# Two layers: attention with routed experts, then oscillator memory with channel mixing

A Trainium2 kernel in raw Bass, and a series of changes to it. Each change is traced through the code, then its result is given.

The kernel processes 16 batches through two layers, and each call of `step(a, b)` runs the first layer of batch `a` beside the second layer of batch `b`, which is one behind. The sync queue moves data, the tensor engine runs the matmuls and transposes, and the scalar, vector and Pool engines share the elementwise work. First-layer matmuls fill the two halves of the PSUM tensor `ring`, with `pa` for statistics, attention values and the expert sum, while `pb`, `pb_k` and `pb_v` serve the second layer. Every kind of result has a semaphore that counts `PER[name]` increments per batch, and `need(eng, name, b, k)` waits for `b * PER[name] + k`. Slots such as `prob` (three), `gsc`, `sig` and `upc` (two each) are reused under those waits.

## The inputs

The reference program's inputs, by name, type and shape:

~~~text
L0_attn_x: float32 [16, 256, 128]
L0_attn_Wqkv: float32 [128, 384]
L0_attn_bqkv: float32 [384]
L0_attn_Wout: float32 [128, 128]
L0_attn_bout: float32 [128]
L0_attn_rel_emb: float32 [511, 8]
L0_ffn_router_w: float32 [128, 16]
L0_ffn_router_b: float32 [16]
L0_ffn_gate_up_proj: float32 [16, 128, 256]
L0_ffn_gate_up_bias: float32 [16, 256]
L0_ffn_down_proj: float32 [16, 128, 128]
L0_ffn_down_bias: float32 [16, 128]
L0_c: float32 [16, 128]
L0_wmod: float32 [128, 768]
L1_attn_Wk: float32 [128, 1024]
L1_attn_Wv: float32 [128, 1024]
L1_attn_Wo: float32 [1024, 128]
L1_attn_gate: float32 [16, 2]
L1_attn_freqs: float32 [16, 64]
L1_ffn_W_r: float32 [128, 128]
L1_ffn_W_k: float32 [128, 128]
L1_ffn_W_v: float32 [128, 128]
L1_ffn_mu_r: float32 [128]
L1_ffn_mu_k: float32 [128]
L1_c: float32 [16, 128]
L1_wmod: float32 [128, 768]
~~~

## The kernel

This version passes the check below. Parts that the changes do not touch are left out, as marked.

~~~python
from contextlib import ExitStack
import concourse.bass as bass
from concourse import mybir
F32 = mybir.dt.float32
BF16 = mybir.dt.bfloat16
I32 = mybir.dt.int32
ALU = mybir.AluOpType
ACT = mybir.ActivationFunctionType
AX_X = mybir.AxisListType.X
P = 128
B = 16
L = 256
D = 128
NT = L // P
H = 16
DH = D // H
E = 16
TOPK = 4
HD = 1024
CT = HD // P
CC = 4
ST = 8
NPT = 3
EPS = 1e-5
ALPHA, LIMIT = 1.702, 7.0
TWO_PI = 6.283185307179586
TWO_PI_IN = 6.283185
PI_IN = 3.1415925
MAGIC = 12582912.0
C1, C2, C3 = 6.28125, 0.0019350051879882812, 3.0199159819567e-07
BIG = 3.0e38
PER = dict(
    x_in=16, xt_ps=1, xt=1, mean1=1, cent1=1, sq1=1, var1=1, veps1=1, rstd1=1, rbc1=1, norm1=1, h1=1,
    qk_ps=1, v_ps=1, q_sb=1, k_sb=1, v_sb=NT, part0=1, rest0=1, part1=1, part2=1, qk_rows=16 * 18,
    s_ps=ST, s_max=ST, neg=1, mp0=1, mr0=1, mp1=1, mp2=1, m_ps=1, m_sb=1, m_rows=16,
    st_ps=ST, prob=ST, pv=ST, den=1, o_sb=NT, ot_ps=1, ot_sb=1, y_ps=1, ya=1, x1=1,
    mean2=1, cent2=1, sq2=1, var2=1, veps2=1, rstd2=1, rbc2=1, norm2=1, h2=1,
    lg_ps=1, lg=1, top8=NT, shift=1, repl=NT, ex=1, exm=NT, esum=1, rsum=1, sc=1,
    sp0=1, sr0=1, sp1=1, sp2=1, sct_ps=1, sctf=1, sctb=1, bc_ps=4, bc=4,
    gu_ps=8, gc=8, sig=8, gsc=8, upc=8, gl=8, act=8, dn=8, y2=1, x2=1, mod_a=1,
    mod_b=1, mean3=1, cent3=1, sq3=1, var3=1, veps3=1, rstd3=1, rbc3=1, norm3=1, h3=1,
    k_ps=CC, v2_ps=CC, turn=CC, frac=CC, sin=CC, fabs=CC, cos=CC, vpos=2 * CC, vas=2 * CC,
    in1=CC, in2=CC, in3=CC, in4=CC, cu1=CC, cu2=CC, cu3=CC, cu4=CC,
    pr1=CC, pr2=CC, pr3=CC, pr4=CC, sum12=CC, sum34=CC, wo=CC, yv=1, x3=1,
    mean4=1, cent4=1, sq4=1, var4=1, veps4=1, rstd4=1, rbc4=1, norm4=1, h4=1,
    dif=1, xr=1, xk=1, rk_ps=1, rsig=1, krel=1, ksq=1, vv_ps=1, rv=1, x4=1, xo_ps=1, xo=1, out=16,
)
def build(nc, x, Wqkv, bqkv, Wout, bout, rel_emb, router_w, router_b, gup, gub, down, downb, c0, wmod0,
          Wk, Wv, Wo, gate, freqs, W_r, W_k, W_v, mu_r, mu_k, c1, wmod1, out):
    with ExitStack() as ctx:
        def sb(name, shape, dt=F32):
            return ctx.enter_context(nc.sbuf_tensor(name, shape, dt))
# ... lines 53 to 166 left out
        ring = ctx.enter_context(nc.psum_tensor("ring", [P, 2, 1024], F32))
        pa = ctx.enter_context(nc.psum_tensor("pa", [P, 512], F32))
        pb_k = ctx.enter_context(nc.psum_tensor("pb_k", [P, 512], F32))
        pb_v = ctx.enter_context(nc.psum_tensor("pb_v", [P, 512], F32))
        pb = ctx.enter_context(nc.psum_tensor("pb", [P, 512], F32))
        pv_ps = pa[:, 0:NT * H * (DH + 1)].rearrange("p (n h d) -> p n h d", n=NT, h=H)
        S = {name: ctx.enter_context(nc.semaphore(name)) for name in PER}
        def setup_sem(name):
            return ctx.enter_context(nc.semaphore("set_" + name))
        ld_w, ld_mod, ld_gu, ld_bias, ld_small, ld_rows = (
            setup_sem(n) for n in ("ld_w", "ld_mod", "ld_gu", "ld_bias", "ld_small", "ld_rows"))
        c_zero, c_pool, c_act, c_pe, c_dve, c_split, c_fill = (
            setup_sem(n) for n in ("zero", "pool", "act", "pe", "dve", "split", "fill"))
        N_W, N_SMALL = 9, 27
        def need(eng, name, b, k):
            v = b * PER[name] + k
            if not isinstance(v, int) or v > 0:
                eng.wait_ge(S[name], v)
        block = ctx.enter_context(nc.Block())
        @block.sync
        def _(sp):
            sp.dma_start(c_in[:, 0, :], c0).then_inc(ld_mod, 16)
            sp.dma_start(c_in[:, 1, :], c1).then_inc(ld_mod, 16)
            sp.dma_start(wmod[:, 0, :], wmod0).then_inc(ld_mod, 16)
            sp.dma_start(wmod[:, 1, :], wmod1).then_inc(ld_mod, 16)
# ... lines 192 to 197 left out
            for n, w in enumerate((W_r, W_k, W_v)):
                sp.dma_start(ffn_raw[:, n, :], w).then_inc(ld_w, 16)
            sp.dma_start(sc_all[:, :, :], gup.rearrange("e h f -> h e f")).then_inc(ld_gu, 16)
            sp.dma_start(wdown[:, :, :], down.rearrange("e i h -> i e h")).then_inc(ld_gu, 16)
            sp.wait_ge(c_split, 5)
            sp.wait_ge(c_zero, 1)
            for n in range(3):
                sp.dma_start(bias_rows[n:n + 1, :, :, :].rearrange("p e g f -> p e (g f)"),
                             bp[:, n, :]).then_inc(ld_rows, 16)
            def load_x(b):
                sp.wait_ge(ld_gu, 32)
                need(sp, "xt_ps", b, 0)
                src = x[bass.ds(b, 1)] if not isinstance(b, int) else x[b:b + 1]
                sp.dma_start(x_in[:, :, :], src.rearrange("a (n p) f -> p (a n) f", p=P)).then_inc(S["x_in"], 16)
            def spread(b):
                sp.wait_ge(ld_gu, 32)
                need(sp, "part2", b, 1)
                need(sp, "den", b, 0)
                for a in range(3):
                    for c in range(3):
                        r = (a * 3 + c) * DH
                        for rows, n, m in ((q_rows, 0, a), (k_rows, 1, c)):
                            sp.dma_start(rows[r:r + DH, :, :],
                                         qk_part[:, m, n, :]).then_inc(S["qk_rows"], 16)
            def spread_max(b):
                need(sp, "m_sb", b, 1)
                sp.dma_start(q_rows[72:75, :, :], m_sb[:, :]).then_inc(S["m_rows"], 16)
            def store(b):
                sp.wait_ge(ld_gu, 32)
                need(sp, "xo", b, 1)
                dst = out[bass.ds(b, 1)] if not isinstance(b, int) else out[b:b + 1]
                sp.dma_start(dst.rearrange("a (n p) f -> p (a n) f", p=P), xo[:, :, :]).then_inc(S["out"], 16)
            def step(a, b):
                if a is not None:
                    load_x(a)
                    spread(a)
                    spread_max(a)
                if b is not None:
                    store(b)
# ... lines 237 to 239 left out
        def _(pool):
# ... lines 241 to 251 left out
            pool.iota(t_int[:, :], pattern=[[1, L]], base=0, channel_multiplier=0).then_inc(c_pool, 1)
            pool.wait_ge(ld_gu, 32)
            pool.tensor_copy(wgu[:, :, 0, :], sc_all[:, :, 0:L:2]).then_inc(c_pool, 1)
            pool.tensor_copy(wgu[:, :, 1, :], sc_all[:, :, 1:L:2]).then_inc(c_pool, 1)
            pool.wait_ge(c_dve, DVE_TRIG + 1)
            pool.tensor_tensor(inv_s[:, :], t_next[:, :], mhalf_w[:, :], ALU.pow).then_inc(c_pool, 1)
            def deviation(b, n, v, r):
                need(pool, "veps" + n, b, 1)
                pool.tensor_tensor(r[:, :], v[:, :], mhalf[:, 0:NT], ALU.pow).then_inc(S["rstd" + n], 1)
            def rest_q(b):
                need(pool, "part0", b, 1)
                need(pool, "q_sb", b, 1)
                need(pool, "k_sb", b, 1)
                pool.tensor_tensor(qk[:, :, :], qk[:, :, :], qk_part[:, 0, :, :], ALU.subtract).then_inc(S["rest0"], 1)
                need(pool, "part1", b, 1)
                need(pool, "rest0", b, 1)
                pool.tensor_tensor(qk_part[:, 2, :, :], qk[:, :, :], qk_part[:, 1, :, :], ALU.subtract).then_inc(S["part2"], 1)
            def residual1(b):
                need(pool, "ya", b, 1)
                need(pool, "xt", b, 1)
                need(pool, "x2", b, 0)
                pool.tensor_tensor(x1[:, :], xt[:, :], ya[:, :], ALU.add).then_inc(S["x1"], 1)
            def expert_pair(b, n):
                sca = sc_all[:, 2 * n:2 * n + 2, :].rearrange("p e t -> p (e t)")
                if n % 2 == 0:
                    need(pool, "bc", b, n // 2 + 1)
                need(pool, "sig", b, n + 1)
                pool.tensor_tensor(gsc[:, n % 2, :], gsc[:, n % 2, :], sca, ALU.mult).then_inc(S["gsc"], 1)
                need(pool, "gsc", b, n + 1)
                pool.tensor_tensor(gsc[:, n % 2, :], sig[:, n % 2, :], gsc[:, n % 2, :], ALU.mult).then_inc(S["gl"], 1)
                need(pool, "upc", b, n + 1)
                need(pool, "gl", b, n + 1)
                pool.tensor_tensor(upc[:, n % 2, :], upc[:, n % 2, :], gsc[:, n % 2, :], ALU.mult).then_inc(S["act"], 1)
            def memory_in(b, c):
                h = c % 2
                need(pool, "vpos", b, 2 * c + 2)
                need(pool, "wo", b, c - 1)
                pool.tensor_tensor(prod[:, h, 0, :], vpos[:, :],
                                   cos_r[:, 2 * c:2 * c + 2, :].rearrange("p k t -> p (k t)"), ALU.mult).then_inc(S["in1"], 1)
                pool.tensor_tensor(prod[:, h, 1, :], vpos[:, :],
                                   sin_r[:, 2 * c:2 * c + 2, :].rearrange("p k t -> p (k t)"), ALU.mult).then_inc(S["in2"], 1)
            def memory_out(b, c):
                h = c % 2
                for n, t in ((0, cos_r), (1, sin_r)):
                    need(pool, "cu" + str(n + 1), b, c + 1)
                    pool.tensor_tensor(prod[:, h, n, :], prod[:, h, n, :],
                                       t[:, 2 * c:2 * c + 2, :].rearrange("p k t -> p (k t)"), ALU.mult).then_inc(S["pr" + str(n + 1)], 1)
                need(pool, "pr1", b, c + 1)
                need(pool, "pr2", b, c + 1)
                pool.tensor_tensor(prod[:, h, 0, :], prod[:, h, 0, :], prod[:, h, 1, :], ALU.add).then_inc(S["sum12"], 1)
            def step(a, b):
                if a is not None:
                    deviation(a, "1", veps, rstd)
                    rest_q(a)
                if b is not None:
                    deviation(b, "3", vepsb, rstdb)
                    memory_in(b, 0)
                    memory_in(b, 1)
                    memory_out(b, 0)
                    memory_out(b, 1)
                    memory_in(b, 2)
                if a is not None:
                    residual1(a)
                    deviation(a, "2", veps, rstd)
                if b is not None:
                    memory_in(b, 3)
                    memory_out(b, 2)
                    memory_out(b, 3)
                    deviation(b, "4", vepsb, rstdb)
                if a is not None:
                    for n in range(8):
                        expert_pair(a, n)
            run(pool, step)
        @block.tensor
        def _(pe):
            mm = nc.tensor.matmul
            tr = nc.tensor.transpose
            pe.wait_ge(c_pool, 5)
            pe.wait_ge(c_dve, 1)
            for l in range(2):
                last = tr(pa[:, l * B:(l + 1) * B], c_in[:, l, :], ident[0:B, 0:B])
            last.then_inc(c_pe, 1)
            pe.wait_ge(c_dve, 2)
            for l in range(2):
                for k in range(6):
# ... lines 337 to 342 left out
            last.then_inc(c_pe, 1)
            pe.wait_ge(c_dve, 3)
            for n in range(NT):
                last = tr(pb_v[:, n * P:(n + 1) * P], rel_rep[:, n, :, :].rearrange("p d h -> p (d h)"), ident[:, :])
            last.then_inc(c_pe, 1)
            pe.wait_ge(c_dve, DVE_SETUP)
            def stats(b, n, src, src_sem, ps, free, sqt, rs):
                need(pe, src_sem, b, 1)
# ... lines 351 to 357 left out
                              stop=True, skip_group_check=True)
                last.then_inc(S["var" + n], 1)
                need(pe, "rstd" + n, b, 1)
                for t in range(NT):
                    last = mm(ps[:, L + t * P:L + (t + 1) * P], lhsT=rs[:, t:t + 1].to_broadcast([P, P]), rhs=ident[:, :],
                              start=True, stop=True, skip_group_check=True)
                last.then_inc(S["rbc" + n], 1)
            def turn_x(b):
                need(pe, "x_in", b, 16)
                need(pe, "gc", b, 0)
                need(pe, "upc", b, 0)
                for n in range(NT):
                    last = tr(ring[:, 0, n * P:(n + 1) * P], x_in[:, n, :], ident[:, :])
                last.then_inc(S["xt_ps"], 1)
            def project(b):
                need(pe, "h1", b, 1)
                for n in range(2):
                    last = mm(ring[:, 1, n * L:(n + 1) * L], lhsT=wqk[:, n, :, :].rearrange("p d h -> p (d h)"), rhs=ht[:, :],
                              start=True, stop=True, skip_group_check=True)
                last.then_inc(S["qk_ps"], 1)
                for n in range(NT):
                    last = mm(ring[:, 1, 512 + n * D:512 + (n + 1) * D], lhsT=ht[:, n * P:(n + 1) * P],
                              rhs=wqkv[:, 2 * D:3 * D], start=True, stop=True, skip_group_check=True)
                last.then_inc(S["v_ps"], 1)
            def scores(b, n):
# ... lines 383 to 388 left out
                    need(pe, "v_sb", b, NT)
                if n >= 2:
                    need(pe, "s_max", b, n - 1)
                for j in range(4):
                    h = 4 * (n % 4) + j
                    last = mm(ring[:, n % 2, j * L:(j + 1) * L], lhsT=q_rows[0:72, h, (n // 4) * P:(n // 4 + 1) * P],
                              rhs=k_rows[0:72, h, :], start=True, stop=True, skip_group_check=True)
                last.then_inc(S["s_ps"], 1)
            def turn_max(b):
                pe.wait_ge(c_dve, DVE_SETUP)
                need(pe, "mp2", b, 1)
                for n in range(NT):
                    last = tr(ring[0:3 * H, 0, :].bitcast(BF16)[:, n * P:(n + 1) * P],
                              mpart[:, n, :, :].rearrange("p a h -> p (a h)"), identb[:, :])
                last.then_inc(S["m_ps"], 1)
            def scores_t(b, n):
                if n == 0:
                    need(pe, "m_rows", b, 16)
                    need(pe, "s_max", b, ST)
                if n == 1:
                    need(pe, "m_sb", b, 1)
                if n >= 2:
                    need(pe, "prob", b, n - 1)
                for j in range(4):
                    h = 2 * n + j // 2
                    last = mm(ring[:, (n + 1) % 2, j * L:(j + 1) * L], lhsT=k_rows[0:75, h, (j % 2) * P:(j % 2 + 1) * P],
                              rhs=q_rows[0:75, h, :], start=True, stop=True, skip_group_check=True)
                last.then_inc(S["st_ps"], 1)
            def values(b, n):
                if n == 0:
                    need(pe, "norm1", b, 1)
                need(pe, "prob", b, n + 1)
                for i in range(2):
                    for q in range(NT):
                        for k in range(NT):
                            last = mm(pv_ps[:, q, 2 * n + i, :], lhsT=prob[:, n % NPT, i, k, q * P:(q + 1) * P],
                                      rhs=vt[:, k, 2 * n + i, :], start=(k == 0), stop=(k == NT - 1), skip_group_check=True)
                last.then_inc(S["pv"], 1)
            def attn_out(b):
                need(pe, "o_sb", b, NT)
                need(pe, "prob", b, ST)
                for n in range(NT):
                    last = tr(ring[:, 1, n * P:(n + 1) * P], o_tok[:, n, :, :].rearrange("p h d -> p (h d)"), ident[:, :])
                last.then_inc(S["ot_ps"], 1)
                need(pe, "ot_sb", b, 1)
                mm(ring[:, 0, 0:L], lhsT=wout[:, :], rhs=o_t[:, :], start=True, stop=True,
                   skip_group_check=True).then_inc(S["y_ps"], 1)
            def router(b):
                need(pe, "h2", b, 1)
                for n in range(NT):
                    last = mm(ring[:, 1, n * E:(n + 1) * E], lhsT=ht[:, n * P:(n + 1) * P], rhs=wrout[:, :],
                              start=True, stop=True, skip_group_check=True)
                last.then_inc(S["lg_ps"], 1)
            def turn_scores(b):
                need(pe, "sp2", b, 1)
                need(pe, "sc", b, 1)
                need(pe, "ya", b, 1)
                for n in range(NT):
                    tr(ring[:, 0, n * P:(n + 1) * P], sc[:, n, :], ident[:, :])
                for n in range(NT):
                    last = tr(ring[:, 0, 512:1024].bitcast(BF16)[:, n * P:(n + 1) * P], sc_part[:, n, :], identb[:, :])
                last.then_inc(S["sct_ps"], 1)
            def broadcast(b, n):
                if n == 0:
                    need(pe, "sctb", b, 1)
                    need(pe, "lg", b, 1)
                if n == 1:
                    need(pe, "sctf", b, 1)
                if n >= 2:
                    need(pe, "bc", b, n - 1)
                for j in range(4):
                    last = mm(ring[:, (n + 1) % 2, j * L:(j + 1) * L], lhsT=sel[:, 4 * n + j, :], rhs=sctb[:, :],
                              start=True, stop=True, skip_group_check=True)
                last.then_inc(S["bc_ps"], 1)
            def gate_up(b, n):
                if n < 2:
                    need(pe, "bc", b, n + 3)
                else:
                    need(pe, "gc", b, n - 1)
                    need(pe, "upc", b, n - 1)
                for g in range(2):
                    for j in range(2):
                        o = ring[:, (n + 1) % 2, g * 512 + j * L:g * 512 + (j + 1) * L]
                        mm(o, lhsT=bias_rows[:, 2 * n + j, g, :], rhs=ones_b[:, :], start=True, stop=False, skip_group_check=True)
                        last = mm(o, lhsT=wgu[:, 2 * n + j, g, :], rhs=ht[:, :], start=False, stop=True, skip_group_check=True)
                last.then_inc(S["gu_ps"], 1)
            def down_bias(b):
                need(pe, "norm2", b, 1)
                need(pe, "sctf", b, 1)
                mm(pa[:, 0:L], lhsT=dbias[:, :], rhs=sct[:, :], start=True, stop=False, skip_group_check=True)
            def down_pair(b, n):
                need(pe, "act", b, n + 1)
                for j in range(2):
                    last = mm(pa[:, 0:L], lhsT=wdown[:, 2 * n + j, :], rhs=upc[:, n % 2, j * L:(j + 1) * L],
                              start=False, stop=(n == 7 and j == 1), skip_group_check=True)
                last.then_inc(S["dn"], 1)
            def phases(b, c):
                if c == 0:
# ... lines 487 to 516 left out
            def channel_mix(b):
# ... lines 518 to 532 left out
                last.then_inc(S["xo_ps"], 1)
            def step(a, b):
                if a is not None:
                    turn_x(a)
                    stats(a, "1", xt[:, :], "xt", pa, (("y2", 0),), sq, rstd)
                    project(a)
                if b is not None:
                    stats(b, "3", xb[:, :], "mod_b", pb, (("norm4", 0),), sqb, rstdb)
                    phases(b, 0)
                if a is not None:
                    for n in range(ST):
                        scores(a, n)
                    turn_max(a)
                if b is not None:
                    phases(b, 1)
                    memory_wo(b, 0)
                if a is not None:
                    for n in range(ST):
                        scores_t(a, n)
                        if n:
                            values(a, n - 1)
                    values(a, ST - 1)
                if b is not None:
                    phases(b, 2)
                    memory_wo(b, 1)
                if a is not None:
                    attn_out(a)
                    stats(a, "2", x1[:, :], "x1", pa, (("den", 1), ("o_sb", NT)), sq, rstd)
                    router(a)
                if b is not None:
                    phases(b, 3)
                    memory_wo(b, 2)
                    memory_wo(b, 3)
                    stats(b, "4", x3[:, :], "x3", pb, (("yv", 1),), sqb, rstdb)
                if a is not None:
                    turn_scores(a)
                    for n in range(4):
                        broadcast(a, n)
                    down_bias(a)
                    for n in range(8):
                        gate_up(a, n)
                        if n:
                            down_pair(a, n - 1)
                    down_pair(a, 7)
                if b is not None:
                    channel_mix(b)
            run(pe, step)
        @block.scalar
        def _(act):
# ... lines 582 to 601 left out
            act.wait_ge(ld_mod, 64)
            af(c_sig[:, :, :], c_in[:, :, :], ACT.Sigmoid).then_inc(c_act, 1)
            act.wait_ge(c_dve, DVE_TRIG)
            ang = prod[:, 0, :, :].rearrange("p a b -> p (a b)")
            tmp = prod[:, 1, :, :].rearrange("p a b -> p (a b)")
            af(sin_r[:, :, :].rearrange("p k t -> p (k t)"), ang, ACT.Sin).then_inc(c_act, 1)
            af(tmp, ang, ACT.Abs).then_inc(c_act, 1)
            act.wait_ge(c_act, 3)
            af(cos_r[:, :, :].rearrange("p k t -> p (k t)"), tmp, ACT.Sin, scale=-1.0, bias=half_pi[:, 0:1]).then_inc(c_act, 1)
            act.wait_ge(c_dve, DVE_SETUP)
            def square(b, n, c, s):
                need(act, "cent" + n, b, 1)
                af(s[:, :], c[:, :], ACT.Square).then_inc(S["sq" + n], 1)
            def modulate(b, n, src, dst, mod, k):
                need(act, "norm" + n, b, 1)
                af(dst, src[:, :], ACT.Identity, scale=mod[:, k + 1:k + 2], bias=mod[:, k:k + 1]).then_inc(S["h" + n], 1)
            def head(b):
                square(b, "1", cent, sq)
                need(act, "dn", b, 0)
                need(act, "mod_a", b, 1)
                modulate(b, "1", cent, ht[:, :], mod_a, 0)
            def part(b):
                need(act, "q_sb", b, 1)
                need(act, "k_sb", b, 1)
                need(act, "qk_rows", b, 0)
                af(qk_part[:, 0, :, :], qk[:, :, :], ACT.Copy).then_inc(S["part0"], 1)
                need(act, "rest0", b, 1)
                af(qk_part[:, 1, :, :], qk[:, :, :], ACT.Copy).then_inc(S["part1"], 1)
            def copy_max(b):
                need(act, "m_ps", b, 1)
                need(act, "m_rows", b, 0)
                af(m_sb[:, :], ring[0:3 * H, 0, :].bitcast(BF16)[:, 0:L], ACT.Copy).then_inc(S["m_sb"], 1)
            def exps(b, n):
                need(act, "st_ps", b, n + 1)
                if n < NPT:
                    need(act, "pv", b, 0)
                else:
                    need(act, "pv", b, n - NPT + 1)
                af(prob[:, n % NPT, :, :, :].rearrange("p i k q -> p (i k q)"), ring[:, (n + 1) % 2, :],
                   ACT.Exp).then_inc(S["prob"], 1)
            def attn_tail(b):
                need(act, "ot_ps", b, 1)
                need(act, "y_ps", b, 0)
                af(o_t[:, :], ring[:, 1, 0:L], ACT.Copy).then_inc(S["ot_sb"], 1)
                need(act, "y_ps", b, 1)
                need(act, "x1", b, 0)
                af(ya[:, :], ring[:, 0, 0:L], ACT.Identity, scale=mod_a[:, 2:3], bias=mod_a[:, 12:13]).then_inc(S["ya"], 1)
                square(b, "2", cent, sq)
                modulate(b, "2", cent, ht[:, :], mod_a, 3)
            def route(b):
                need(act, "shift", b, 1)
                need(act, "exm", b, 0)
                af(ex[:, :, :], lsh[:, :, :], ACT.Exp).then_inc(S["ex"], 1)
                need(act, "sct_ps", b, 1)
                need(act, "bc_ps", b, 0)
                af(sctb[:, :], ring[:, 0, 512:1024].bitcast(BF16)[:, 0:L], ACT.Copy).then_inc(S["sctb"], 1)
                need(act, "dn", b, 0)
                af(sct[:, :], ring[:, 0, 0:L], ACT.Copy).then_inc(S["sctf"], 1)
                for n in range(4):
                    need(act, "bc_ps", b, n + 1)
                    need(act, "gsc", b, 0)
                    af(sc_all[:, 4 * n:4 * n + 4, :].rearrange("p e t -> p (e t)"), ring[:, (n + 1) % 2, :],
                       ACT.Copy).then_inc(S["bc"], 1)
            def sigmoid(b, n):
                need(act, "gc", b, n + 1)
                need(act, "gl", b, n - 1)
                af(sig[:, n % 2, :], gsc[:, n % 2, :], ACT.Sigmoid, scale=ALPHA).then_inc(S["sig"], 1)
            def head_b(b):
                square(b, "3", centb, sqb)
                need(act, "dif", b, 0)
                need(act, "xr", b, 0)
                need(act, "xk", b, 0)
                modulate(b, "3", centb, hb[:, 1:L + 1], mod_b, 6)
            def phase(b, c):
                h = c % 2
                need(act, "k_ps", b, c + 1)
                need(act, "frac", b, c)
                af(turn[:, :], pb_k[:, :], ACT.Identity, bias=magic[:, 0:1]).then_inc(S["turn"], 1)
                need(act, "v2_ps", b, c + 1)
                need(act, "in1", b, c)
                need(act, "in2", b, c)
                for j in range(2):
                    af(vpos[:, j * L:(j + 1) * L], pb_v[:, j * L:(j + 1) * L], ACT.Copy,
                       scale=gcol[:, 0, 2 * c + j:2 * c + j + 1]).then_inc(S["vpos"], 1)
                need(act, "in3", b, c)
                need(act, "in4", b, c)
                for j in range(2):
                    af(vas[:, j * L:(j + 1) * L], pb_v[:, j * L:(j + 1) * L], ACT.Copy,
                       scale=gcol[:, 1, 2 * c + j:2 * c + j + 1]).then_inc(S["vas"], 1)
                need(act, "frac", b, c + 1)
                need(act, "pr4", b, c - 1)
                need(act, "in4", b, c - 1)
                af(sin_t[:, h, :, 1:L + 1], frac[:, h, :].rearrange("p (k t) -> p k t", k=2), ACT.Sin,
                   scale=-TWO_PI_IN).then_inc(S["sin"], 1)
                need(act, "cos", b, c)
                af(fabs[:, :], frac[:, h, :], ACT.Abs).then_inc(S["fabs"], 1)
                need(act, "fabs", b, c + 1)
                need(act, "pr3", b, c - 1)
                need(act, "in3", b, c - 1)
                af(cos_t[:, h, :, 1:L + 1], fabs[:, :].rearrange("p (k t) -> p k t", k=2), ACT.Sin,
                   scale=-TWO_PI_IN, bias=half_pi[:, 0:1]).then_inc(S["cos"], 1)
            def mix(b):
                square(b, "4", centb, sqb)
                modulate(b, "4", centb, hb[:, 1:L + 1], mod_b, 9)
            def mix_out(b):
                need(act, "rk_ps", b, 1)
                need(act, "rv", b, 0)
                af(rsig[:, :], pb_k[:, 0:L], ACT.Sigmoid).then_inc(S["rsig"], 1)
                need(act, "ksq", b, 0)
                af(ksq[:, :], pb_k[:, L:2 * L], ACT.Relu).then_inc(S["krel"], 1)
                need(act, "krel", b, 1)
                need(act, "vv_ps", b, 0)
                af(ksq[:, :], ksq[:, :], ACT.Square).then_inc(S["ksq"], 1)
                need(act, "xo_ps", b, 1)
                need(act, "out", b, 0)
                af(xo[:, :, :].rearrange("p n f -> p (n f)"), pb_v[:, L:2 * L], ACT.Copy).then_inc(S["xo"], 1)
            def step(a, b):
                if a is not None:
                    head(a)
                    part(a)
                if b is not None:
                    head_b(b)
                    phase(b, 0)
                    phase(b, 1)
                if a is not None:
                    copy_max(a)
                    for n in range(ST):
                        exps(a, n)
                if b is not None:
                    phase(b, 2)
                if a is not None:
                    attn_tail(a)
                if b is not None:
                    phase(b, 3)
                    mix(b)
                if a is not None:
                    route(a)
                    for n in range(8):
                        sigmoid(a, n)
                if b is not None:
                    mix_out(b)
            run(act, step)
        @block.vector
        def _(dve):
# ... lines 746 to 749 left out
            def done(ins, wait=True):
                count[0] += 1
                ins.then_inc(c_dve, 1)
                if wait:
                    dve.wait_ge(c_dve, count[0])
            dve.memset(mean_w[:, :], 1.0 / D)
            dve.memset(ones_b[:, :], 1.0)
# ... lines 757 to 827 left out
            def centre(b, n, src, dst, ps):
                need(dve, "mean" + n, b, 1)
                other, same = {"1": ("h2", 0), "2": ("h1", 1), "3": ("h4", 0), "4": ("h3", 1)}[n]
                need(dve, other, b, same)
                tt(dst[:, :], src[:, :], ps[:, 0:L], ALU.subtract).then_inc(S["cent" + n], 1)
            def scale(b, n, c, v, ps):
                need(dve, "var" + n, b, 1)
                ts(v[:, :], ps[:, L:L + NT], EPS, None, ALU.add).then_inc(S["veps" + n], 1)
                need(dve, "rbc" + n, b, 1)
                tt(c[:, :], c[:, :], ps[:, L:2 * L], ALU.mult).then_inc(S["norm" + n], 1)
            def at_batch(t, b):
                return t[:, :, b:b + 1] if isinstance(b, int) else t[:, :, bass.ds(b, 1)]
            def head(b):
                need(dve, "xt_ps", b, 1)
                need(dve, "x1", b, 0)
                nc.vector.tensor_copy(xt[:, :], ring[:, 0, 0:L]).then_inc(S["xt"], 1)
                need(dve, "xt", b, 1)
                need(dve, "x2", b, 0)
                nc.vector.tensor_copy(mod_a[:, :].rearrange("p (k a) -> p k a", a=1), at_batch(mods, b)).then_inc(S["mod_a"], 1)
                centre(b, "1", xt, cent, pa)
                scale(b, "1", cent, veps, pa)
            def project(b):
                need(dve, "qk_ps", b, 1)
                need(dve, "part2", b, 0)
                ts(qk[:, 0, :], ring[:, 1, 0:L], bcol[:, 0:1], float(DH) ** -0.5, ALU.add, ALU.mult).then_inc(S["q_sb"], 1)
                tt(qk[:, 1, :], ring[:, 1, L:2 * L], relb[:, :], ALU.add).then_inc(S["k_sb"], 1)
                need(dve, "v_ps", b, 1)
                need(dve, "pv", b, 0)
                for n in range(NT):
                    tt(vt[:, n, :, 0:DH], ring[:, 1, 512 + n * D:512 + (n + 1) * D].rearrange("p (h d) -> p h d", d=DH),
                       vbias[:, :].rearrange("p (h d) -> p h d", d=DH), ALU.add).then_inc(S["v_sb"], 1)
            def maxima(b, n):
                need(dve, "s_ps", b, n + 1)
                nc.vector.tensor_reduce(smax[:, n // 4, 4 * (n % 4):4 * (n % 4) + 4],
                                        ring[:, n % 2, :].rearrange("p (h k) -> p h k", h=4), AX_X, ALU.max).then_inc(S["s_max"], 1)
            def split_max(b):
                need(dve, "s_max", b, ST)
                ts(negm[:, :, :], smax[:, :, :], -1.0, None, ALU.mult).then_inc(S["neg"], 1)
                need(dve, "neg", b, 1)
                nc.vector.tensor_copy(mpart[:, :, 0, :], negm[:, :, :]).then_inc(S["mp0"], 1)
# ... lines 868 to 873 left out
            def attn_norm(b):
                need(dve, "pv", b, ST)
                nc.vector.reciprocal(rden[:, :, :], pv_ps[:, :, :, DH]).then_inc(S["den"], 1)
                need(dve, "den", b, 1)
                need(dve, "ot_ps", b, 0)
                for n in range(NT):
                    tt(o_tok[:, n, :, :], pv_ps[:, n, :, 0:DH],
                       rden[:, n, :].rearrange("p (h a) -> p h a", a=1).to_broadcast([P, H, DH]), ALU.mult).then_inc(S["o_sb"], 1)
            def norm2(b):
                centre(b, "2", x1, cent, pa)
                scale(b, "2", cent, veps, pa)
            def route(b):
                need(dve, "lg_ps", b, 1)
                rb = rbias[:, :].rearrange("p (a e) -> p a e", a=1).to_broadcast([P, NT, E])
                tt(lg[:, :, TOPK:], ring[:, 1, 0:NT * E].rearrange("p (n e) -> p n e", e=E), rb, ALU.add).then_inc(S["lg"], 1)
                dve.wait_ge(c_dve, DVE_SETUP)
                need(dve, "lg", b, 1)
                for n in range(NT):
                    nc.vector.max(top8[:, n, :], lg[:, n, :]).then_inc(S["top8"], 1)
                need(dve, "top8", b, NT)
                tt(lsh[:, :, :], lg[:, :, TOPK:], top8[:, :, 4:5].to_broadcast([P, NT, E]), ALU.subtract).then_inc(S["shift"], 1)
                for n in range(NT):
                    nc.vector.match_replace(out=repl[:, n, :], in_to_replace=top8[:, n, :], in_values=lg[:, n, :],
                                            imm_value=-BIG).then_inc(S["repl"], 1)
                need(dve, "repl", b, NT)
# ... lines 899 to 912 left out
                need(dve, "sp0", b, 1)
                tt(srest[:, :, :], sc[:, :, 0:E], sc_part[:, :, 0:E], ALU.subtract).then_inc(S["sr0"], 1)
                need(dve, "sr0", b, 1)
                nc.vector.tensor_copy(sc_part[:, :, E:2 * E], srest[:, :, :]).then_inc(S["sp1"], 1)
                need(dve, "sp1", b, 1)
                tt(sc_part[:, :, 2 * E:3 * E], srest[:, :, :], sc_part[:, :, E:2 * E], ALU.subtract).then_inc(S["sp2"], 1)
            def expert_pair(b, n):
                need(dve, "gu_ps", b, n + 1)
                need(dve, "act", b, n - 1)
                ts(gsc[:, n % 2, :], ring[:, (n + 1) % 2, 0:512], LIMIT, None, ALU.min).then_inc(S["gc"], 1)
                need(dve, "dn", b, n - 1)
                ts(upc[:, n % 2, :], ring[:, (n + 1) % 2, 512:1024], LIMIT + 1.0, 1.0 - LIMIT, ALU.min,
                   ALU.max).then_inc(S["upc"], 1)
            def experts_out(b):
                need(dve, "dn", b, 8)
                ts(ya[:, :], pa[:, 0:L], mod_a[:, 5:6], None, ALU.mult).then_inc(S["y2"], 1)
                need(dve, "y2", b, 1)
                need(dve, "mod_b", b, 0)
                tt(x2[:, :], x1[:, :], ya[:, :], ALU.add).then_inc(S["x2"], 1)
            def head_b(b):
                need(dve, "x2", b, 1)
                nc.vector.tensor_copy(mod_b[:, :].rearrange("p (k a) -> p k a", a=1), at_batch(mods, b))
                nc.vector.tensor_copy(xb[:, :], x2[:, :]).then_inc(S["mod_b"], 1)
                need(dve, "mod_b", b, 1)
                centre(b, "3", xb, centb, pb)
                scale(b, "3", centb, vepsb, pb)
            def memory_a(b, c):
                h = c % 2
                need(dve, "turn", b, c + 1)
                need(dve, "fabs", b, c - 1)
                stt(out=frac[:, h, :], in0=turn[:, :], scalar=MAGIC, in1=pb_k[:, :], op0=ALU.subtract,
                    op1=ALU.subtract).then_inc(S["frac"], 1)
# ... lines 945 to 967 left out
            def memory_end(b):
                need(dve, "wo", b, CC)
                stt(out=dif[:, :], in0=pb[:, 0:L], scalar=mod_b[:, 8:9], in1=inv_s[:, :], op0=ALU.mult,
                    op1=ALU.mult).then_inc(S["yv"], 1)
                need(dve, "yv", b, 1)
                tt(x3[:, :], xb[:, :], dif[:, :], ALU.add).then_inc(S["x3"], 1)
            def mix(b):
                centre(b, "4", x3, centb, pb)
                scale(b, "4", centb, vepsb, pb)
            def mix_in(b):
                need(dve, "h4", b, 1)
                tt(dif[:, :], hb[:, 1:L + 1], hb[:, 0:L], ALU.subtract).then_inc(S["dif"], 1)
                need(dve, "dif", b, 1)
                need(dve, "rk_ps", b, 0)
                stt(out=xr[:, :], in0=dif[:, :], scalar=mu[:, 0:1], in1=hb[:, 0:L], op0=ALU.mult, op1=ALU.add).then_inc(S["xr"], 1)
                stt(out=xk[:, :], in0=dif[:, :], scalar=mu[:, 1:2], in1=hb[:, 0:L], op0=ALU.mult, op1=ALU.add).then_inc(S["xk"], 1)
            def mix_out(b):
                need(dve, "vv_ps", b, 1)
                need(dve, "rsig", b, 1)
                stt(out=xr[:, :], in0=pb_v[:, 0:L], scalar=mod_b[:, 11:12], in1=rsig[:, :], op0=ALU.mult,
                    op1=ALU.mult).then_inc(S["rv"], 1)
                need(dve, "rv", b, 1)
                need(dve, "xo_ps", b, 0)
                tt(x4[:, :], x3[:, :], xr[:, :], ALU.add).then_inc(S["x4"], 1)
            def step(a, b):
                if a is not None:
                    head(a)
                    project(a)
                if b is not None:
                    head_b(b)
                    memory_a(b, 0)
                if a is not None:
                    for n in range(ST):
                        maxima(a, n)
                    split_max(a)
                if b is not None:
                    memory_a(b, 1)
                    memory_b(b, 0)
                    memory_b(b, 1)
                    memory_a(b, 2)
                if a is not None:
                    attn_norm(a)
                    norm2(a)
                if b is not None:
                    memory_a(b, 3)
                    memory_b(b, 2)
                    memory_b(b, 3)
                    memory_end(b)
                    mix(b)
                if a is not None:
                    route(a)
                    for n in range(8):
                        expert_pair(a, n)
                    experts_out(a)
                if b is not None:
                    mix_in(b)
                    mix_out(b)
            run(dve, step)
DVE_TRIG = 11
DVE_SETUP = 29
def run(eng, step):
    step(0, None)
    step(1, 0)
    with eng.Fori(2, B) as a:
        step(a, a - 1)
    step(None, B - 1)
_INS = ['L0_attn_x', 'L0_attn_Wqkv', 'L0_attn_bqkv', 'L0_attn_Wout', 'L0_attn_bout', 'L0_attn_rel_emb',
        'L0_ffn_router_w', 'L0_ffn_router_b', 'L0_ffn_gate_up_proj', 'L0_ffn_gate_up_bias', 'L0_ffn_down_proj',
        'L0_ffn_down_bias', 'L0_c', 'L0_wmod', 'L1_attn_Wk', 'L1_attn_Wv', 'L1_attn_Wo', 'L1_attn_gate',
        'L1_attn_freqs', 'L1_ffn_W_r', 'L1_ffn_W_k', 'L1_ffn_W_v', 'L1_ffn_mu_r', 'L1_ffn_mu_k', 'L1_c', 'L1_wmod']
def kernel(**inputs):
    import numpy as _np
    import concourse.bacc as _bacc
    from concourse import mybir as _mybir
    from concourse.bass_utils import run_bass_kernel_spmd as _run
    nc = _bacc.Bacc("TRN2", target_bir_lowering=False, num_devices=1)
    arrays, args = {}, []
    for name in _INS:
        a = _np.ascontiguousarray(inputs[name])
        arrays[f"in_{name}_dram"] = a
        args.append(nc.dram_tensor(f"in_{name}_dram", a.shape, _mybir.dt.from_np(a.dtype), kind="ExternalInput").ap())
    args.append(nc.dram_tensor("out_dram", (B, L, D), _mybir.dt.float32, kind="ExternalOutput").ap())
# ... lines 1050 to 1053 left out
~~~

## The check

Each version is built for the chip and then run in the instruction-level simulator with its race detector on. The run must end, and the outputs must be finite and agree with the reference within bounds. A version can fail by a data race (a PSUM bank conflict among them), a semaphore race, a deadlock, NaN or inf, wrong values, a read of memory that it has not written, or a refusal by the build. The simulator fills memory that was never written with NaN and refuses most reads of bytes that still belong to an earlier tile.

## Change 1, to the kernel above

~~~diff
--- before.py
+++ after.py
@@ -210,9 +210,8 @@
                 src = x[bass.ds(b, 1)] if not isinstance(b, int) else x[b:b + 1]
                 sp.dma_start(x_in[:, :, :], src.rearrange("a (n p) f -> p (a n) f", p=P)).then_inc(S["x_in"], 16)
             def spread(b):
-                sp.wait_ge(ld_gu, 32)
                 need(sp, "part2", b, 1)
-                need(sp, "den", b, 0)
+                need(sp, "st_ps", b, 0)
                 for a in range(3):
                     for c in range(3):
                         r = (a * 3 + c) * DH
@@ -223,7 +222,6 @@
                 need(sp, "m_sb", b, 1)
                 sp.dma_start(q_rows[72:75, :, :], m_sb[:, :]).then_inc(S["m_rows"], 16)
             def store(b):
-                sp.wait_ge(ld_gu, 32)
                 need(sp, "xo", b, 1)
                 dst = out[bass.ds(b, 1)] if not isinstance(b, int) else out[b:b + 1]
                 sp.dma_start(dst.rearrange("a (n p) f -> p (a n) f", p=P), xo[:, :, :]).then_inc(S["out"], 16)
~~~

This change drops the `ld_gu` waits from `spread` and `store` on the sync queue and has `spread` wait on `st_ps` where it waited on `den`. Two things are to be checked: whether `st_ps` at `b * ST` covers every read of `q_rows` and `k_rows` by the previous batch's `scores_t`, and whether the `ld_gu` wait in `load_x` precedes every `spread` and `store`.

`spread` writes rows 0 to 71 of `q_rows` and `k_rows` with 18 DMAs. On the tensor queue `scores` reads rows `0:72` and `scores_t` reads rows `0:75`. Each of the `ST` = 8 calls of `scores_t` ends in `last.then_inc(S["st_ps"], 1)`, so `need(sp, "st_ps", b, 0)` waits for 8b, every call of batches 0 to b - 1. The Trainium skill's page "TensorE: Matmul & The Clock Gate" states that matmuls complete in program order, and `step` issues a batch's `scores` before its `scores_t`. At 8b both sets of reads are over. For b = 0 there is no earlier read and `need` skips the wait.

`ld_gu` receives 16 from the load of `gup` and 16 from the load of `down`, which makes 32. `load_x` keeps `sp.wait_ge(ld_gu, 32)`. The sync queue's `step` calls `load_x(a)`, `spread(a)`, `spread_max(a)` and then `store(b)`, and the first call is `step(0, None)`. The sequencer therefore passes that wait before it issues any `spread` or `store`, and the two dropped waits asked for nothing more.

Verdict: it passes the check.

Result: the version passed the check.

## Change 2, on top of change 1

~~~diff
--- before.py
+++ after.py
@@ -179,6 +179,8 @@
             setup_sem(n) for n in ("zero", "pool", "act", "pe", "dve", "split", "fill"))
         N_W, N_SMALL = 9, 27
         def need(eng, name, b, k):
+            if not isinstance(b, int):
+                k = max(k, 0)
             v = b * PER[name] + k
             if not isinstance(v, int) or v > 0:
                 eng.wait_ge(S[name], v)
@@ -222,6 +224,7 @@
                 need(sp, "m_sb", b, 1)
                 sp.dma_start(q_rows[72:75, :, :], m_sb[:, :]).then_inc(S["m_rows"], 16)
             def store(b):
+                sp.wait_ge(ld_gu, 32)
                 need(sp, "xo", b, 1)
                 dst = out[bass.ds(b, 1)] if not isinstance(b, int) else out[b:b + 1]
                 sp.dma_start(dst.rearrange("a (n p) f -> p (a n) f", p=P), xo[:, :, :]).then_inc(S["out"], 16)
@@ -393,8 +396,8 @@
                               rhs=k_rows[0:72, h, :], start=True, stop=True, skip_group_check=True)
                 last.then_inc(S["s_ps"], 1)
             def turn_max(b):
-                pe.wait_ge(c_dve, DVE_SETUP)
                 need(pe, "mp2", b, 1)
+                need(pe, "s_max", b, ST - 1)
                 for n in range(NT):
                     last = tr(ring[0:3 * H, 0, :].bitcast(BF16)[:, n * P:(n + 1) * P],
                               mpart[:, n, :, :].rearrange("p a h -> p (a h)"), identb[:, :])
@@ -415,7 +418,7 @@
             def values(b, n):
                 if n == 0:
                     need(pe, "norm1", b, 1)
-                need(pe, "prob", b, n + 1)
+                    need(pe, "prob", b, n + 1)
                 for i in range(2):
                     for q in range(NT):
                         for k in range(NT):
@@ -462,7 +465,8 @@
                 if n < 2:
                     need(pe, "bc", b, n + 3)
                 else:
-                    need(pe, "gc", b, n - 1)
+                    need(pe, "sig", b, n - 1)
+                    need(pe, "gsc", b, n - 1)
                     need(pe, "upc", b, n - 1)
                 for g in range(2):
                     for j in range(2):
@@ -1025,8 +1029,7 @@
 DVE_SETUP = 29
 def run(eng, step):
     step(0, None)
-    step(1, 0)
-    with eng.Fori(2, B) as a:
+    with eng.Fori(1, B) as a:
         step(a, a - 1)
     step(None, B - 1)
 _INS = ['L0_attn_x', 'L0_attn_Wqkv', 'L0_attn_bqkv', 'L0_attn_Wout', 'L0_attn_bout', 'L0_attn_rel_emb',
~~~

This change clamps negative `k` in `need` for loop batches, starts the loop at 1, restores a wait in `store`, and alters waits in `turn_max`, `values` and `gate_up`. Two things are to be checked: whether each `values(b, n)` with `n` above 0 runs after `exps(b, n)` has written its `prob` slot, and whether every clamped threshold is reachable where its engine waits.

`exps(b, n)` writes slot `n % NPT` of `prob` and raises `prob` to 8b + n + 1. `values(b, n)` reads that slot on the tensor queue, and its `need(pe, "prob", b, n + 1)` now stands under `if n == 0:`. The tensor queue runs `scores_t(0)`, `scores_t(1)`, `values(0)`, `scores_t(2)`, `values(1)`. Up to `values(1)` the waits on `prob` are 8b + 1 from `values(0)` and `need(pe, "prob", b, n - 1)` in `scores_t(2)`, again 8b + 1.

`values(b, 1)` needs 8b + 2. `exps(b, 1)` starts once `st_ps` reaches 8b + 2 and can still be writing slot 1 while the matmuls read it. A gap remains at every later n, because `scores_t(b, n)` covers only the exponentials up to n - 2 and `values(b, n - 1)` follows it; the last call, `values(b, 7)`, has no further `scores_t` before it and is short by two.

A clamped threshold is `b * PER[name]`, which counts only earlier batches, whose calls every engine's `step` issues in an earlier pass. Those waits can be met. The read of `prob` slot 1 is already unordered in `step(0, None)`.

Verdict: it fails with a data race.

Result: the version failed with a data race.

~~~text
RaceCondition: Single-core race (core 0)
READ(prob) without proper synchronization with prior op WRITE(prob) which is Activation instruction #41, but this READ is only synchronized with Activation instructions through #40.
Prior Instruction I-1476 : ACT Activation wait:S[st_ps]>=2 out=[dt.float32@prob_set+1024:[[3072, 128], [1, 1024]]] in=[dt.float32@ring_set:[[2048, 128], [1, 1024]], 0, 1, 0] func=ActivationFunctionType.Exp  update:S[prob]++1
Current Instruction I-599 :  PE Matmult out=[dt.float32@pa_set+18:[[512, 128], [1, 9]]] in=[dt.float32@vt_set+18:[[288, 128], [1, 9]], dt.float32@prob_set+1024:[[3072, 128], [1, 128]]] start_tensor_calc=True stop_tensor_calc=False tile_size=(128, 128) tile_position=(0, 0) 
~~~

## Change 3, to the kernel above

~~~diff
--- before.py
+++ after.py
@@ -923,6 +923,13 @@
                 need(dve, "dn", b, n - 1)
                 ts(upc[:, n % 2, :], ring[:, (n + 1) % 2, 512:1024], LIMIT + 1.0, 1.0 - LIMIT, ALU.min,
                    ALU.max).then_inc(S["upc"], 1)
+                need(dve, "act", b, n - 1)
+                if n % 2 == 0:
+                    need(dve, "bc", b, n // 2 + 1)
+                need(dve, "sig", b, n + 1)
+                stt(out=gsc[:, n % 2, :], in0=ring[:, (n + 1) % 2, 0:512], scalar=LIMIT,
+                    in1=sc_all[:, 2 * n:2 * n + 2, :].rearrange("p e t -> p (e t)"), op0=ALU.min,
+                    op1=ALU.mult).then_inc(S["gsc"], 1)
             def experts_out(b):
                 need(dve, "dn", b, 8)
                 ts(ya[:, :], pa[:, 0:L], mod_a[:, 5:6], None, ALU.mult).then_inc(S["y2"], 1)
@@ -1027,8 +1034,7 @@
 DVE_SETUP = 29
 def run(eng, step):
     step(0, None)
-    step(1, 0)
-    with eng.Fori(2, B) as a:
+    with eng.Fori(1, B) as a:
         step(a, a - 1)
     step(None, B - 1)
 _INS = ['L0_attn_x', 'L0_attn_Wqkv', 'L0_attn_bqkv', 'L0_attn_Wout', 'L0_attn_bout', 'L0_attn_rel_emb',
~~~

This change adds to the vector engine's `expert_pair` a fused clamp-and-multiply that writes `gsc` and increments its semaphore, and starts the loop at 1. Two things are to be checked: whether the writes of `gsc` by both `expert_pair` functions are ordered and total `PER["gsc"]` increments per batch, and whether waits with negative `k` are valid when the loop's `b` is 0.

On the vector queue `expert_pair` now writes `gsc[:, n % 2, :]` twice: the clamp counted by `gc`, then the added `stt`, counted by `gsc`. Pool's first multiply reads and writes the same slot. For b = 0 and n = 0 the `stt` and that multiply both wait for `bc` at 1 and `sig` at 1, and neither waits for the other. Once `sigmoid(0, 0)` is done, Pool's read of slot 0 and the vector engine's write of it have no order. The total is wrong too: 8 + 8 = 16 increments against `PER["gsc"]` of 8.

The `stt` also reads `ring` after `upc` is counted, outside what `gate_up` waits for. That fault comes later: `gate_up(0, 2)` is queued behind `down_pair(0, 0)`, which waits for `act` at 1, and Pool counts `act` only after the multiply above.

With the loop's `b` at 0 the test `v > 0` does not apply, and `need(pool, "wo", b, c - 1)` asks for -1 at c = 0. The race on `gsc` is met before that, in `step(0, None)`.

Verdict: it fails with a data race.

Result: the version failed with a data race.

~~~text
RaceCondition: Single-core race (core 0)
READ(gsc) without proper synchronization with prior op WRITE(gsc) which is DVE instruction #106, but this READ is only synchronized with DVE instructions through #104.
Prior Instruction I-2107 : DVE TensorScalarPtr wait:S[sig]>=1 out=[dt.float32@gsc_set:[[1024, 128], [1, 512]]] in=[dt.float32@ring_set+1024:[[2048, 128], [1, 512]], 7, dt.float32@sc_all_set:[[4096, 128], [1, 512]]] op0=AluOpType.min reverse0=False op1=AluOpType.mult reverse1=False apply_transpose=False is_tensor_scalar_addr=False is_scalar_tensor_tensor=True is_tensor_tensor_scan=False negate_second_output=False  update:S[gsc]++1
[cut]
~~~

## Change 4, to the kernel above

~~~diff
--- before.py
+++ after.py
@@ -179,6 +179,8 @@
             setup_sem(n) for n in ("zero", "pool", "act", "pe", "dve", "split", "fill"))
         N_W, N_SMALL = 9, 27
         def need(eng, name, b, k):
+            if not isinstance(b, int):
+                k = max(k, 0)
             v = b * PER[name] + k
             if not isinstance(v, int) or v > 0:
                 eng.wait_ge(S[name], v)
@@ -1027,8 +1029,7 @@
 DVE_SETUP = 29
 def run(eng, step):
     step(0, None)
-    step(1, 0)
-    with eng.Fori(2, B) as a:
+    with eng.Fori(1, B) as a:
         step(a, a - 1)
     step(None, B - 1)
 _INS = ['L0_attn_x', 'L0_attn_Wqkv', 'L0_attn_bqkv', 'L0_attn_Wout', 'L0_attn_bout', 'L0_attn_rel_emb',
~~~

This change makes `need` raise a negative `k` to 0 when the batch is a loop value, and folds the peeled `step(1, 0)` into a loop that starts at 1. Two things are to be checked: whether every raised threshold, `b * PER[name]`, is reached without work queued behind the waiting instruction, and whether the first loop pass, with `b` equal to 0, matches `step(1, 0)`.

The printed negative offsets are -1 at the first n or c: `act` and `dn` on the vector engine (8b), `gl` on the scalar engine (8b), and `wo`, `fabs`, `in3`, `in4`, `pr3` and `pr4` (4b). The first three count through `expert_pair(b - 1, 7)` on Pool and `down_pair(b - 1, 7)` on the tensor engine. `in3` and `in4` are already awaited at 4b earlier in `phase(b, 0)`, where k = c = 0. The rest also count batches before b only. In every engine's `step` the calls for batch b - 1 of a layer stand one pass before those for batch b, so no counted work is queued behind the waiting instruction.

With loop `b` at 0 each raised threshold is 0 * `PER[name]` = 0, which a semaphore meets at once; `step(1, 0)` skipped those waits through `v > 0`. Positive offsets give the same numbers. For a = 1 a raised wait asks for `PER[name]`, all of batch 0. `bass.ds(b, 1)` selects the same batch as `b:b + 1`, so the first pass does the work of the peeled call.

Verdict: it passes the check.

Result: the version passed the check.

## Change 5, to the kernel above

~~~diff
--- before.py
+++ after.py
@@ -663,9 +663,9 @@
                     af(sc_all[:, 4 * n:4 * n + 4, :].rearrange("p e t -> p (e t)"), ring[:, (n + 1) % 2, :],
                        ACT.Copy).then_inc(S["bc"], 1)
             def sigmoid(b, n):
-                need(act, "gc", b, n + 1)
+                need(act, "gu_ps", b, n + 1)
                 need(act, "gl", b, n - 1)
-                af(sig[:, n % 2, :], gsc[:, n % 2, :], ACT.Sigmoid, scale=ALPHA).then_inc(S["sig"], 1)
+                af(sig[:, n % 2, :], ring[:, (n + 1) % 2, 0:512], ACT.Sigmoid, scale=ALPHA).then_inc(S["sig"], 1)
             def head_b(b):
                 square(b, "3", centb, sqb)
                 need(act, "dif", b, 0)
@@ -886,7 +886,6 @@
                 need(dve, "lg_ps", b, 1)
                 rb = rbias[:, :].rearrange("p (a e) -> p a e", a=1).to_broadcast([P, NT, E])
                 tt(lg[:, :, TOPK:], ring[:, 1, 0:NT * E].rearrange("p (n e) -> p n e", e=E), rb, ALU.add).then_inc(S["lg"], 1)
-                dve.wait_ge(c_dve, DVE_SETUP)
                 need(dve, "lg", b, 1)
                 for n in range(NT):
                     nc.vector.max(top8[:, n, :], lg[:, n, :]).then_inc(S["top8"], 1)
~~~

This change has `sigmoid` wait on `gu_ps` and read the gate half of `ring` instead of the clamped `gsc`, and removes the `c_dve` wait from `route`. Two things are to be checked: whether `gate_up` refills a `ring` half only after `sigmoid` has read it, and whether Pool's `expert_pair` multiplies `gsc` only after the clamp counted by `gc` has written it.

`gate_up(b, n)` with n of 2 or more refills half `(n + 1) % 2`, which `sigmoid(b, n - 2)` reads. On the tensor queue `down_pair(b, n - 2)` stands before it and waits for `act` at 8b + n - 1. Pool counts that after waiting for `sig` at 8b + n - 1, so the refill comes after the sigmoid's read.

Pool's `expert_pair` waits for `bc` and `sig` and never for `gc`. `sig` used to carry `gc`; `sigmoid` now waits for `gu_ps` and for `gl` of an earlier pair, neither of which covers this clamp, so Pool's multiply of `gsc` is unordered with the clamp's write.

That fault needs `sig` at 1, and an earlier one arises before it. At n = 0 the scalar engine reads `ring[:, 1, 0:512]` once `gu_ps` reaches 1, and the vector engine's clamp reads the same columns on the same wait. 512 fp32 values are 2048 bytes, one bank, and no wait joins the two engines. The Trainium skill's page "PSUM — Partial Sum Buffer" states that two engines in one bank and quadrant collide, reads against reads included, and colliding readers get wrong data.

Verdict: it fails with a data race.

Result: the version failed with a data race.

~~~text
PsumBankConflict: PSUM bank conflict (core 0): Activation READ(ring) and the earlier DVE READ(ring) both use PSUM bank 2, partitions 0-31, and nothing orders them: the earlier instruction is DVE instruction #104 and engine Activation is only synchronized with DVE instructions through #103. Two engines may not access one 2048-byte PSUM bank within the same 32-partition quadrant at the same time, reads included and whether or not their bytes overlap (here partitions 0-127 on DVE and 0-127 on Activation): the bank is one single-ported RAM per partition and the hardware does not arbitrate. On trn2 the NEFF runs to completion and NRT reports TRAINIUM_NC_ERROR_TYPE_PSUM_COLLISION (NRT_EXEC_COMPLETED_WITH_ERR, code 1004), a colliding read can return corrupted data and a colliding Activation or DVE write is mostly dropped; measured for every pairing of a PE write, an Activation read or write and a DVE read or write in one block, clean across quadrants and across banks. Order the two with a semaphore wait, or put them on different banks. (neuron-cc's scheduler fences such pairs, in a pass concourse does not run; Tile serializes the accesses to each PSUM bank.)
[cut]
~~~

## Change 6, on top of change 1

~~~diff
--- before.py
+++ after.py
@@ -28,6 +28,7 @@
 PI_IN = 3.1415925
 MAGIC = 12582912.0
 C1, C2, C3 = 6.28125, 0.0019350051879882812, 3.0199159819567e-07
+SIG_LIMIT = 1.0 / (1.0 + 2.718281828459045 ** (-ALPHA * LIMIT))
 BIG = 3.0e38
 PER = dict(
     x_in=16, xt_ps=1, xt=1, mean1=1, cent1=1, sq1=1, var1=1, veps1=1, rstd1=1, rbc1=1, norm1=1, h1=1,
@@ -37,7 +38,7 @@
     mean2=1, cent2=1, sq2=1, var2=1, veps2=1, rstd2=1, rbc2=1, norm2=1, h2=1,
     lg_ps=1, lg=1, top8=NT, shift=1, repl=NT, ex=1, exm=NT, esum=1, rsum=1, sc=1,
     sp0=1, sr0=1, sp1=1, sp2=1, sct_ps=1, sctf=1, sctb=1, bc_ps=4, bc=4,
-    gu_ps=8, gc=8, sig=8, gsc=8, upc=8, gl=8, act=8, dn=8, y2=1, x2=1, mod_a=1,
+    gu_ps=8, sig=8, gsc=8, upc=8, gl=8, act=8, dn=8, dn_all=1, y2=1, x2=1, mod_a=1,
     mod_b=1, mean3=1, cent3=1, sq3=1, var3=1, veps3=1, rstd3=1, rbc3=1, norm3=1, h3=1,
     k_ps=CC, v2_ps=CC, turn=CC, frac=CC, sin=CC, fabs=CC, cos=CC, vpos=2 * CC, vas=2 * CC,
     in1=CC, in2=CC, in3=CC, in4=CC, cu1=CC, cu2=CC, cu3=CC, cu4=CC,
@@ -205,7 +206,6 @@
                 sp.dma_start(bias_rows[n:n + 1, :, :, :].rearrange("p e g f -> p e (g f)"),
                              bp[:, n, :]).then_inc(ld_rows, 16)
             def load_x(b):
-                sp.wait_ge(ld_gu, 32)
                 need(sp, "xt_ps", b, 0)
                 src = x[bass.ds(b, 1)] if not isinstance(b, int) else x[b:b + 1]
                 sp.dma_start(x_in[:, :, :], src.rearrange("a (n p) f -> p (a n) f", p=P)).then_inc(S["x_in"], 16)
@@ -270,12 +270,8 @@
                 need(pool, "x2", b, 0)
                 pool.tensor_tensor(x1[:, :], xt[:, :], ya[:, :], ALU.add).then_inc(S["x1"], 1)
             def expert_pair(b, n):
-                sca = sc_all[:, 2 * n:2 * n + 2, :].rearrange("p e t -> p (e t)")
-                if n % 2 == 0:
-                    need(pool, "bc", b, n // 2 + 1)
+                need(pool, "gsc", b, n + 1)
                 need(pool, "sig", b, n + 1)
-                pool.tensor_tensor(gsc[:, n % 2, :], gsc[:, n % 2, :], sca, ALU.mult).then_inc(S["gsc"], 1)
-                need(pool, "gsc", b, n + 1)
                 pool.tensor_tensor(gsc[:, n % 2, :], sig[:, n % 2, :], gsc[:, n % 2, :], ALU.mult).then_inc(S["gl"], 1)
                 need(pool, "upc", b, n + 1)
                 need(pool, "gl", b, n + 1)
@@ -362,8 +358,9 @@
                 last.then_inc(S["rbc" + n], 1)
             def turn_x(b):
                 need(pe, "x_in", b, 16)
-                need(pe, "gc", b, 0)
+                need(pe, "gsc", b, 0)
                 need(pe, "upc", b, 0)
+                need(pe, "sig", b, 0)
                 for n in range(NT):
                     last = tr(ring[:, 0, n * P:(n + 1) * P], x_in[:, n, :], ident[:, :])
                 last.then_inc(S["xt_ps"], 1)
@@ -393,8 +390,8 @@
                               rhs=k_rows[0:72, h, :], start=True, stop=True, skip_group_check=True)
                 last.then_inc(S["s_ps"], 1)
             def turn_max(b):
-                pe.wait_ge(c_dve, DVE_SETUP)
                 need(pe, "mp2", b, 1)
+                need(pe, "s_max", b, ST - 1)
                 for n in range(NT):
                     last = tr(ring[0:3 * H, 0, :].bitcast(BF16)[:, n * P:(n + 1) * P],
                               mpart[:, n, :, :].rearrange("p a h -> p (a h)"), identb[:, :])
@@ -462,7 +459,8 @@
                 if n < 2:
                     need(pe, "bc", b, n + 3)
                 else:
-                    need(pe, "gc", b, n - 1)
+                    need(pe, "sig", b, n - 1)
+                    need(pe, "gsc", b, n - 1)
                     need(pe, "upc", b, n - 1)
                 for g in range(2):
                     for j in range(2):
@@ -615,7 +613,7 @@
                 af(dst, src[:, :], ACT.Identity, scale=mod[:, k + 1:k + 2], bias=mod[:, k:k + 1]).then_inc(S["h" + n], 1)
             def head(b):
                 square(b, "1", cent, sq)
-                need(act, "dn", b, 0)
+                need(act, "dn_all", b, 0)
                 need(act, "mod_a", b, 1)
                 modulate(b, "1", cent, ht[:, :], mod_a, 0)
             def part(b):
@@ -653,7 +651,7 @@
                 need(act, "sct_ps", b, 1)
                 need(act, "bc_ps", b, 0)
                 af(sctb[:, :], ring[:, 0, 512:1024].bitcast(BF16)[:, 0:L], ACT.Copy).then_inc(S["sctb"], 1)
-                need(act, "dn", b, 0)
+                need(act, "dn_all", b, 0)
                 af(sct[:, :], ring[:, 0, 0:L], ACT.Copy).then_inc(S["sctf"], 1)
                 for n in range(4):
                     need(act, "bc_ps", b, n + 1)
@@ -661,9 +659,9 @@
                     af(sc_all[:, 4 * n:4 * n + 4, :].rearrange("p e t -> p (e t)"), ring[:, (n + 1) % 2, :],
                        ACT.Copy).then_inc(S["bc"], 1)
             def sigmoid(b, n):
-                need(act, "gc", b, n + 1)
+                need(act, "gu_ps", b, n + 1)
                 need(act, "gl", b, n - 1)
-                af(sig[:, n % 2, :], gsc[:, n % 2, :], ACT.Sigmoid, scale=ALPHA).then_inc(S["sig"], 1)
+                af(sig[:, n % 2, :], ring[:, (n + 1) % 2, 0:512], ACT.Sigmoid, scale=ALPHA).then_inc(S["sig"], 1)
             def head_b(b):
                 square(b, "3", centb, sqb)
                 need(act, "dif", b, 0)
@@ -884,7 +882,6 @@
                 need(dve, "lg_ps", b, 1)
                 rb = rbias[:, :].rearrange("p (a e) -> p a e", a=1).to_broadcast([P, NT, E])
                 tt(lg[:, :, TOPK:], ring[:, 1, 0:NT * E].rearrange("p (n e) -> p n e", e=E), rb, ALU.add).then_inc(S["lg"], 1)
-                dve.wait_ge(c_dve, DVE_SETUP)
                 need(dve, "lg", b, 1)
                 for n in range(NT):
                     nc.vector.max(top8[:, n, :], lg[:, n, :]).then_inc(S["top8"], 1)
@@ -917,7 +914,11 @@
             def expert_pair(b, n):
                 need(dve, "gu_ps", b, n + 1)
                 need(dve, "act", b, n - 1)
-                ts(gsc[:, n % 2, :], ring[:, (n + 1) % 2, 0:512], LIMIT, None, ALU.min).then_inc(S["gc"], 1)
+                if n % 2 == 0:
+                    need(dve, "bc", b, n // 2 + 1)
+                sca = sc_all[:, 2 * n:2 * n + 2, :].rearrange("p e t -> p (e t)")
+                stt(out=gsc[:, n % 2, :], in0=ring[:, (n + 1) % 2, 0:512], scalar=LIMIT, in1=sca, op0=ALU.min,
+                    op1=ALU.mult).then_inc(S["gsc"], 1)
                 need(dve, "dn", b, n - 1)
                 ts(upc[:, n % 2, :], ring[:, (n + 1) % 2, 512:1024], LIMIT + 1.0, 1.0 - LIMIT, ALU.min,
                    ALU.max).then_inc(S["upc"], 1)
@@ -1025,8 +1026,7 @@
 DVE_SETUP = 29
 def run(eng, step):
     step(0, None)
-    step(1, 0)
-    with eng.Fori(2, B) as a:
+    with eng.Fori(1, B) as a:
         step(a, a - 1)
     step(None, B - 1)
 _INS = ['L0_attn_x', 'L0_attn_Wqkv', 'L0_attn_bqkv', 'L0_attn_Wout', 'L0_attn_bout', 'L0_attn_rel_emb',
~~~

This change fuses the gate clamp and score multiply on the vector engine, feeds `sigmoid` from `ring`, replaces `gc` waits, moves two `dn` waits to `dn_all`, drops setup waits and starts the loop at 1. Two things are to be checked: whether `dn_all` is incremented once per batch after the last `down_pair`, and whether waits with negative `k` are valid when the loop's `b` is 0.

`PER` gains `dn_all=1`, so no unchanged line can index it, and the diff names it otherwise only in two waits. `down_pair` still ends in `last.then_inc(S["dn"], 1)`, so `dn_all` stays 0. In `step(0, None)` both waits compute 0 and are skipped; `head(a)` at a = 1 asks for 1 and would stall the scalar engine. In that same first loop pass b is 0, and `need(pool, "wo", b, c - 1)` asks for -1 at c = 0. Both faults lie behind `step(0, None)`.

`step(0, None)` already holds an earlier one. `sigmoid(0, 0)` reads `ring[:, 1, 0:512]` once `gu_ps` reaches 1. The vector engine's `stt` reads the same columns, 2048 bytes and so one bank, after `gu_ps` at 1 and `bc` at 1. The `bc` copies precede the sigmoid on the scalar queue, so that wait does not cover it, and neither side waits for the other's result. The Trainium skill's page "PSUM — Partial Sum Buffer" counts two reads by different engines in one bank and quadrant as a collision that corrupts data.

Verdict: it fails with a data race.

Result: the version failed with a data race.

~~~text
PsumBankConflict: PSUM bank conflict (core 0): DVE READ(ring) and the earlier Activation READ(ring) both use PSUM bank 2, partitions 0-31, and nothing orders them: the earlier instruction is Activation instruction #59 and engine DVE is only synchronized with Activation instructions through #57. Two engines may not access one 2048-byte PSUM bank within the same 32-partition quadrant at the same time, reads included and whether or not their bytes overlap (here partitions 0-127 on Activation and 0-127 on DVE): the bank is one single-ported RAM per partition and the hardware does not arbitrate. On trn2 the NEFF runs to completion and NRT reports TRAINIUM_NC_ERROR_TYPE_PSUM_COLLISION (NRT_EXEC_COMPLETED_WITH_ERR, code 1004), a colliding read can return corrupted data and a colliding Activation or DVE write is mostly dropped; measured for every pairing of a PE write, an Activation read or write and a DVE read or write in one block, clean across quadrants and across banks. Order the two with a semaphore wait, or put them on different banks. (neuron-cc's scheduler fences such pairs, in a pass concourse does not run; Tile serializes the accesses to each PSUM bank.)
[cut]
~~~

## Change 7, on top of change 4

~~~diff
--- before.py
+++ after.py
@@ -212,9 +212,8 @@
                 src = x[bass.ds(b, 1)] if not isinstance(b, int) else x[b:b + 1]
                 sp.dma_start(x_in[:, :, :], src.rearrange("a (n p) f -> p (a n) f", p=P)).then_inc(S["x_in"], 16)
             def spread(b):
-                sp.wait_ge(ld_gu, 32)
                 need(sp, "part2", b, 1)
-                need(sp, "den", b, 0)
+                need(sp, "st_ps", b, 0)
                 for a in range(3):
                     for c in range(3):
                         r = (a * 3 + c) * DH
@@ -397,8 +396,8 @@
                               rhs=k_rows[0:72, h, :], start=True, stop=True, skip_group_check=True)
                 last.then_inc(S["s_ps"], 1)
             def turn_max(b):
-                pe.wait_ge(c_dve, DVE_SETUP)
                 need(pe, "mp2", b, 1)
+                need(pe, "s_max", b, ST - 1)
                 for n in range(NT):
                     last = tr(ring[0:3 * H, 0, :].bitcast(BF16)[:, n * P:(n + 1) * P],
                               mpart[:, n, :, :].rearrange("p a h -> p (a h)"), identb[:, :])
@@ -466,7 +465,8 @@
                 if n < 2:
                     need(pe, "bc", b, n + 3)
                 else:
-                    need(pe, "gc", b, n - 1)
+                    need(pe, "sig", b, n - 1)
+                    need(pe, "gsc", b, n - 1)
                     need(pe, "upc", b, n - 1)
                 for g in range(2):
                     for j in range(2):
~~~

This change has `spread` wait on `st_ps` instead of `ld_gu` and `den`, `turn_max` on `s_max` instead of `c_dve`, and `gate_up` on `sig` and `gsc` instead of `gc`. Two things are to be checked: whether `sig` and `gsc` at `n - 1` imply the `ring` half's gate columns have been read, and whether `st_ps` covers all earlier reads of `q_rows` and `k_rows`.

`gate_up(b, n)` with n of 2 or more refills the half whose gate columns the vector engine's clamp of pair n - 2 reads, raising `gc` to 8b + n - 1. `sigmoid(b, n - 2)` waits for exactly that `gc` and then raises `sig` to 8b + n - 1. Pool multiplies pair n - 2 after that `sig` and raises `gsc` to the same number. `need(pe, "sig", b, n - 1)` therefore carries the clamp's read, `gsc` follows it, and the kept `upc` wait covers the other 512 columns.

`scores` and `scores_t` read `q_rows` and `k_rows` on the tensor queue, where matmuls complete in order. The last matmul of each of the 8 `scores_t` calls counts `st_ps`, so 8b stands after every such read of batches 0 to b - 1. `load_x(a)`, ahead of `spread(a)`, keeps `sp.wait_ge(ld_gu, 32)`.

In `turn_max`, `s_max` at 8b + 7 covers `maxima(b, 6)`, the last reader of `ring` half 0, and the tensor prologue already waits for `c_dve` at `DVE_SETUP`.

Verdict: it passes the check.

Result: the version passed the check.
